# A change to a kernel

A Trainium2 kernel in Tile. Each change is traced through the code before it is run; then its result is given, and at the end why.

## The inputs

From the reference program:

~~~python
kernel_name = 'mk_flamingo_gated_d2_seqx_r4_9e6c19'
~~~

The reference program's inputs, by name, type and shape:

~~~text
x: float32 [4, 512, 256]
ctx_2048: float32 [4, 512, 512]
g_xattn: float32 [2]
g_ffn: float32 [2]
L0_xattn_w_qkv: float32 [768, 256]
L0_xattn_w_proj: float32 [256, 256]
L0_xattn_b_proj: float32 [256]
L0_ffn_Win: float32 [256, 64]
L0_ffn_bin_: float32 [64]
L0_ffn_W1: float32 [64, 16]
L0_ffn_b1: float32 [64, 16]
L0_ffn_W2: float32 [64, 16]
L0_ffn_b2: float32 [64]
L0_ffn_Wout: float32 [64, 256]
L0_ffn_bout: float32 [256]
L1_xattn_Wq: float32 [256, 1024]
L1_xattn_Wkv: float32 [512, 2048]
L1_xattn_null_kv: float32 [2, 64]
L1_xattn_Wout: float32 [1024, 256]
L1_xattn_ln_scale: float32 [256]
L1_xattn_ln_bias: float32 [256]
L1_ffn_Wg: float32 [256, 8]
L1_ffn_bg: float32 [8]
L1_ffn_W1: float32 [8, 256, 1024]
L1_ffn_W2: float32 [8, 1024, 256]
L1_ffn_W3: float32 [8, 256, 1024]
~~~

## The kernel

This version passes the check below.

~~~python
from contextlib import ExitStack
import concourse.bass as bass
import concourse.tile as tile
from concourse import mybir
from concourse.masks import make_identity
from concourse._compat import with_exitstack
FP = mybir.dt.float32
FR = mybir.dt.float32r
BF = mybir.dt.bfloat16
I32 = mybir.dt.int32
AF = mybir.ActivationFunctionType
ALU = mybir.AluOpType
AX = mybir.AxisListType
PSUM = bass.MemoryType.PSUM
DRAM = bass.MemoryType.DRAM
NOSYNC = mybir.DependencyInfo(mybir.DependencyClass.NoSync, mybir.DependencyReason.DATA)
B, N, D, C = 4, 512, 256, 512
NT = B * N
NTILE = NT // 128
QT = N // 128
H = 16
E = 8
XW = 257
NSLOT = (2 * NT - E) // 128 + E
SKEW = 2
STOP = "x4"
class Steps:
    def __init__(self):
        self.at = {}
    def add(self, step, fn):
        self.at.setdefault(step, []).append(fn)
    def spread(self, first, end, fns):
        for i, fn in enumerate(fns):
            self.add(first + i * (end - first) // len(fns), fn)
    def run(self):
        s = min(self.at)
        while s <= max(self.at):
            for fn in self.at.get(s, []):
                fn()
            s += 1
@with_exitstack
def tile_flamingo(ctx: ExitStack, tc: tile.TileContext, a: dict, out: bass.AP):
    nc = tc.nc
    def split(hi, lo, src, eng=None):
        (eng or nc.scalar.copy)(hi, src)
        nc.vector.tensor_tensor(lo, src, hi.bitcast(FP), ALU.subtract)
    def mm3(o, lh, ll, rh, rl, first=True, last=True):
        nc.tensor.matmul(o, lh, rh, start=first, stop=False)
        nc.tensor.matmul(o, lh, rl, start=False, stop=False)
        nc.tensor.matmul(o, ll, rh, start=False, stop=last)
    const = ctx.enter_context(tc.tile_pool(name="const", bufs=1))
    ident = const.tile([128, 128], FP, name="ident")
    make_identity(nc, ident)
    x = const.tile([128, NTILE, D], FP, name="x")
    for b in range(B):
        nc.sync.dma_start(
            x[:, b * QT : (b + 1) * QT, :],
            a["x"][b * N : (b + 1) * N, :].rearrange("(n p) d -> p n d", p=128),
        )
    gates = const.tile([128, 4], FP, name="gates")
    nc.scalar.dma_start(gates[:, 0:2], a["g_xattn"].partition_broadcast(128))
    nc.scalar.dma_start(gates[:, 2:4], a["g_ffn"].partition_broadcast(128))
    gt = const.tile([128, 4], FP, name="gt")
    nc.scalar.activation(gt, gates, AF.Tanh)
    stat = ctx.enter_context(tc.tile_pool(name="stat", bufs=4))
    def layernorm(dsts, srcs, eps):
        n = len(srcs)
        st = stat.tile([128, n, 6], FP, name="bnst")
        mv = stat.tile([128, n, 2], FP, name="bnmv")
        for i, src in enumerate(srcs):
            nc.vector.bn_stats(st[:, i], src)
            nc.vector.bn_aggr(mv[:, i], st[:, i])
        v = stat.tile([128, n], FP, name="bnv")
        y = stat.tile([128, n], FP, name="bny")
        t = stat.tile([128, n], FP, name="bnt")
        nc.vector.tensor_scalar(v, mv[:, :, 1], eps, None, ALU.add)
        rsqrt(y, v, t)
        for i, (dst, src) in enumerate(zip(dsts, srcs)):
            nc.vector.tensor_scalar(dst, src, mv[:, i, 0:1], y[:, i : i + 1], ALU.subtract, ALU.mult)
    def rsqrt(y, v, t):
        nc.vector.tensor_scalar(t.bitcast(I32), v.bitcast(I32), 1, None, ALU.logical_shift_right)
        nc.vector.tensor_scalar(y.bitcast(I32), t.bitcast(I32), -1.0, float(0x5F3759DF), ALU.mult, ALU.add)
        for _ in range(3):
            nc.vector.tensor_tensor(t, y, y, ALU.mult)
            nc.vector.tensor_tensor(t, t, v, ALU.mult)
            nc.vector.tensor_scalar(t, t, -0.5, 1.5, ALU.mult, ALU.add)
            nc.vector.tensor_tensor(y, y, t, ALU.mult)
    iota8 = const.tile([128, 8], FP, name="iota8")
    nc.gpsimd.iota(iota8, [[1, 8]], base=-8, channel_multiplier=0, allow_small_or_imprecise_dtypes=True)
    row8 = const.tile([128, 8], FP, name="row8")
    nc.gpsimd.iota(row8, [[NT, 8]], base=0, channel_multiplier=0, allow_small_or_imprecise_dtypes=True)
    tokid = const.tile([128, NTILE], I32, name="tokid")
    nc.gpsimd.iota(tokid, [[128, NTILE]], base=0, channel_multiplier=1)
    tri = const.tile([128, 128], BF, name="tri")
    nc.gpsimd.memset(tri, 1.0)
    nc.gpsimd.affine_select(tri, tri, [[1, 128]], ALU.is_gt, 0.0, base=0, channel_multiplier=-1)
    onesb = const.tile([128, 128], BF, name="onesb")
    nc.gpsimd.memset(onesb, 1.0)
    count = const.tile([128, 8], FP, name="count")
    nc.gpsimd.memset(count, 0.0)
    psum = ctx.enter_context(ExitStack())
    p_mm = psum.enter_context(tc.tile_pool(name="p_mm", bufs=2, space=PSUM))
    p_s = psum.enter_context(tc.tile_pool(name="p_s", bufs=3, space=PSUM))
    p_st = psum.enter_context(tc.tile_pool(name="p_st", bufs=2, space=PSUM))
    p_av = psum.enter_context(tc.tile_pool(name="p_av", bufs=1, space=PSUM))
    dram = ctx.enter_context(tc.tile_pool(name="dram", bufs=1, space=DRAM))
    pools = ctx.enter_context(ExitStack())
    nvb = const.tile([12, 128], BF, name="nvb")
    ndb = const.tile([12, 128], BF, name="ndb")
    with tc.tile_pool(name="nullp", bufs=1) as npool:
        nvf = npool.tile([12, 128], FP, name="nvf")
        nc.scalar.dma_start(nvf[:, 0:64], a["null_kv"][1].partition_broadcast(12))
        nc.scalar.dma_start(nvf[:, 64:128], a["null_kv"][1].partition_broadcast(12))
        nmask = npool.tile([12, 4, 128], FP, name="nmask")
        nc.scalar.dma_start(nmask, a["nmask"])
        nv3 = npool.tile([12, 3, 128], BF, name="nv3")
        nvr = npool.tile([12, 128], FP, name="nvr")
        nc.vector.tensor_copy(nv3[:, 0], nvf)
        nc.vector.tensor_tensor(nvr, nvf, nv3[:, 0], ALU.subtract)
        nc.vector.tensor_copy(nv3[:, 1], nvr)
        nc.vector.tensor_tensor(nv3[:, 2], nvr, nv3[:, 1], ALU.subtract)
        nvs = npool.tile([12, 3, 128], FP, name="nvs")
        nc.vector.tensor_tensor(nvs, nv3, nmask[:, 0:3], ALU.mult)
        nc.vector.tensor_tensor(nvr, nvs[:, 0], nvs[:, 1], ALU.add)
        nc.vector.tensor_tensor(nvb, nvr, nvs[:, 2], ALU.add)
        nc.vector.tensor_copy(ndb, nmask[:, 3])
    wbig = pools.enter_context(tc.tile_pool(name="wbig", bufs=1))
    work = pools.enter_context(tc.tile_pool(name="work", bufs=2))
    vpool = pools.enter_context(tc.tile_pool(name="vpool", bufs=2))
    av = p_av.tile([128, N], FP, name="av")
    nc.vector.memset(av, 0.0)
    scr = {}
    for b in range(B):
        scr["k0", b] = dram.tile([3, D, 2 * N], BF, name=f"k0_{b}")
        scr["q0", b] = dram.tile([3, D, N], BF, name=f"q0_{b}")
        scr["k1", b] = dram.tile([2, 1024, N], FP, name=f"k1_{b}")
        scr["q1", b] = dram.tile([2, 1024, N], FP, name=f"q1_{b}")
        scr["v1", b] = dram.tile([N, 1024], FP, name=f"v1_{b}")
    xs_d = dram.tile([8 * NT + 128, XW], FP, name="xs_d")
    def load_split(pool, src, k, n, tag):
        w = pool.tile([128, 2, k, n], FR, name=tag)
        for kk in range(k):
            for n0 in range(0, n, N):
                n1 = min(n, n0 + N)
                r = work.tile([128, N], FP, name="raw")
                nc.scalar.dma_start(r[:, : n1 - n0], src[kk * 128 : (kk + 1) * 128, n0:n1])
                split(w[:, 0, kk, n0:n1], w[:, 1, kk, n0:n1], r[:, : n1 - n0], nc.vector.tensor_copy)
        return w[:, 0], w[:, 1]
    def split3(dst, src, scale):
        n = src.shape[-1]
        r1 = work.tile([128, n], FP, name="r1")
        nc.scalar.activation(dst[:, 0, :], src, AF.Copy, scale=scale)
        nc.vector.scalar_tensor_tensor(r1, src, scale, dst[:, 0, :], ALU.mult, ALU.subtract)
        nc.vector.tensor_copy(dst[:, 1, :], r1)
        nc.vector.tensor_tensor(dst[:, 2, :], r1, dst[:, 1, :], ALU.subtract)
    QPART = [0, 0, 1, 1, 0, 2]
    KPART = [0, 1, 0, 1, 2, 0]
    box = {}
    def normT(b):
        def norm():
            xn = box["xn", b] = work.tile([128, QT, D], FP, name="xn", bufs=1)
            layernorm([xn[:, t] for t in range(QT)], [x[:, b * QT + t, :] for t in range(QT)], 1e-5)
        def tr(k):
            if k == 0:
                box["xnT", b] = work.tile([128, 2, 2, N], FR, name="xnT")
            xnT, xn = box["xnT", b], box["xn", b]
            pt = p_mm.tile([128, N], FP, name="mm")
            for t in range(QT):
                nc.tensor.transpose(pt[:, t * 128 : (t + 1) * 128], xn[:, t, k * 128 : (k + 1) * 128], ident)
            split(xnT[:, 0, k, :], xnT[:, 1, k, :], pt)
        return [norm, lambda: tr(0), lambda: tr(1)]
    wq0 = load_split(wbig, a["w_qkvT"], 2, 3 * D, "wA")
    def prep0(b):
        kscr, qscr = scr["k0", b], scr["q0", b]
        def loads():
            v0 = box["v0", b] = vpool.tile([128, 8, H, 17], FP, name="v")
            nc.gpsimd.memset(v0[:, :, :, 16:17], 1.0)
            for c in range(QT):
                nc.sync.dma_start(
                    v0[:, c, :, 0:16],
                    a["ctx"][b, c * 128 : (c + 1) * 128, D : 2 * D].rearrange("p (h d) -> p h d", h=H),
                )
        def ek(k):
            ekt = work.tile([128, N], FP, name="raw")
            nc.sync.dma_start(ekt, a["ctxT"][b, k * 128 : (k + 1) * 128, :])
            parts = work.tile([128, 3, N], BF, name="st2")
            split3(parts, ekt, 1.0)
            nc.gpsimd.dma_start(kscr[:, k * 128 : (k + 1) * 128, 0:N].rearrange("s p n -> p s n"), parts)
        def qk(w, m):
            xnT = box["xnT", b]
            ps = p_mm.tile([128, N], FP, name="mm")
            cols = slice(w * D + m * 128, w * D + (m + 1) * 128)
            for k in range(2):
                mm3(ps, wq0[0][:, k, cols], wq0[1][:, k, cols], xnT[:, 0, k, :], xnT[:, 1, k, :], k == 0, k == 1)
            parts = work.tile([128, 3, N], BF, name="st2")
            split3(parts, ps, 0.25 if w == 0 else 1.0)
            dst = (qscr if w == 0 else kscr)[:, m * 128 : (m + 1) * 128, (0 if w == 0 else N) :]
            nc.gpsimd.dma_start(dst.rearrange("s p n -> p s n"), parts)
        def vv(t):
            xnT = box["xnT", b]
            ps = p_mm.tile([128, D], FP, name="mm")
            tok = slice(t * 128, (t + 1) * 128)
            for k in range(2):
                mm3(ps, xnT[:, 0, k, tok], xnT[:, 1, k, tok], wq0[0][:, k, 2 * D :], wq0[1][:, k, 2 * D :], k == 0, k == 1)
            nc.scalar.copy(box["v0", b][:, QT + t, :, 0:16], ps.rearrange("p (h d) -> p h d", h=H))
        return (
            [loads, *normT(b)]
            + [(lambda w=w, m=m: qk(w, m)) for m in range(2) for w in range(2)]
            + [(lambda k=k: ek(k)) for k in range(2)]
            + [(lambda t=t: vv(t)) for t in range(QT)]
        )
    for f in prep0(0):
        f()
    with ExitStack() as kv:
        kvw = kv.enter_context(tc.tile_pool(name="kvw", bufs=1))
        kvx = kv.enter_context(tc.tile_pool(name="kvx", bufs=5))
        kvs = kv.enter_context(tc.tile_pool(name="kvs", bufs=2))
        wkv = kvw.tile([128, 2, 4, 2048], FR, name="wkv")
        cts = {}
        def ctx_part(b, k):
            r = kvs.tile([128, N], FP, name="ctr")
            nc.sync.dma_start(r, a["ctxT"][b, k * 128 : (k + 1) * 128, :])
            t = kvx.tile([128, 2, N], FR, name="ct")
            split(t[:, 0], t[:, 1], r)
            cts[b, k] = t
        z = kvs.tile([128, XW], FP, name="z", bufs=1)
        nc.gpsimd.memset(z, 0.0)
        nc.gpsimd.iota(z[:, D : D + 1].bitcast(I32), [[0, 1]], base=NT, channel_multiplier=1)
        def fill(i0, i1):
            nc.gpsimd.dma_start(
                xs_d[i0 * 128 : i1 * 128, :].rearrange("(n p) d -> p n d", p=128),
                z[:, None, :].to_broadcast([128, i1 - i0, XW]),
            )
        for k in range(4):
            ctx_part(0, k)
            for half in range(4):
                cols = slice(half * N, half * N + N)
                r = work.tile([128, N], FP, name="raw")
                nc.scalar.dma_start(r, a["Wkv"][k * 128 : (k + 1) * 128, cols])
                split(wkv[:, 0, k, cols], wkv[:, 1, k, cols], r, nc.vector.tensor_copy)
        for b in range(B):
            for m in range(8):
                ps = p_st.tile([128, N], FP, name="st")
                cols = slice(m * 128, (m + 1) * 128)
                for k in range(4):
                    ct = cts[b, k]
                    mm3(ps, wkv[:, 0, k, cols], wkv[:, 1, k, cols], ct[:, 0], ct[:, 1], k == 0, k == 3)
                st = kvs.tile([128, 2, N], FR, name="kst")
                split(st[:, 0], st[:, 1], ps)
                nc.sync.dma_start(scr["k1", b][:, cols, :].rearrange("s p n -> p s n"), st.bitcast(FP))
                at = (b * 8 + m) * 4
                fill(at, at + (4 if at < 8 * NT // 128 - 4 else 5))
            for t in range(QT):
                tok = slice(t * 128, (t + 1) * 128)
                for half in range(2):
                    ps = p_st.tile([128, N], FP, name="st")
                    cols = slice(1024 + half * N, 1024 + half * N + N)
                    for k in range(4):
                        ct = cts[b, k]
                        mm3(ps, ct[:, 0, tok], ct[:, 1, tok], wkv[:, 0, k, cols], wkv[:, 1, k, cols], k == 0, k == 3)
                    st = kvs.tile([128, N], FP, name="vst")
                    nc.scalar.copy(st, ps)
                    nc.sync.dma_start(scr["v1", b][tok, half * N : half * N + N], st)
            if b + 1 < B:
                for k in range(4):
                    ctx_part(b + 1, k)
    wp = pools.enter_context(tc.tile_pool(name="wsmall", bufs=1))
    opool = pools.enter_context(tc.tile_pool(name="ops", bufs=3))
    pp = pools.enter_context(tc.tile_pool(name="pp", bufs=12))
    otp = pools.enter_context(tc.tile_pool(name="ot", bufs=9))
    tmp = pools.enter_context(tc.tile_pool(name="tmp", bufs=2))
    def load(name, src, shape):
        t = wp.tile(shape, FP, name=name)
        nc.scalar.dma_start(t, src)
        return t
    wpr = load("wpr", a["w_projT"].rearrange("(k p) n -> p k n", p=128), [128, 2, D])
    winh, winl = load_split(wp, a["Win"], 2, 64, "win")
    rep = wp.tile([128, 8, 128], FR, name="rep")
    for k in range(2):
        r_ = work.tile([128, N], FP, name="raw")
        nc.scalar.dma_start(r_, a["rep"][:, k * N : (k + 1) * N])
        nc.vector.tensor_copy(rep[:, 4 * k : 4 * k + 4], r_.rearrange("p (i f) -> p i f", f=128))
    w2m = load("w2m", a["w2mask"], [128, 2, 32])
    w2c = load("w2c", a["W2c"], [128, 8])
    w2b = wp.tile([128, 8, 32], FP, name="w2b")
    for i in range(8):
        nc.vector.tensor_scalar(w2b[:, i], w2m[:, i // 4], w2c[:, i : i + 1], None, ALU.mult)
    def gated(name, src, gate):
        t = load(name, src.partition_broadcast(128), [128, D])
        nc.vector.tensor_scalar(t, t, gate, None, ALU.mult)
        return t
    bpr = gated("bpr", a["b_proj"], gt[:, 0:1])
    bou = gated("bou", a["bout"], gt[:, 2:3])
    gsc = gated("gsc", a["ln_scale"], gt[:, 1:2])
    gbi = gated("gbi", a["ln_bias"], gt[:, 1:2])
    bin_ = load("bin", a["bin_"], [64, 1])
    w1c = load("w1c", a["W1c"], [128, 8])
    b1c = load("b1c", a["b1c"], [128, 8])
    b2p = load("b2p", a["b2p"], [128, 1])
    wop = load("wop", a["Woutp"], [128, D])
    wo1 = load("wo1", a["Wout1"].rearrange("(k p) n -> p k n", p=128), [128, 8, D])
    wg = load("wg", a["Wg"].rearrange("(k p) n -> p k n", p=128), [128, 2, 8])
    bg = load("bg", a["bg"].partition_broadcast(128), [128, 8])
    ones64 = wp.tile([128, 64], FP, name="ones64")
    nc.gpsimd.memset(ones64, 1.0)
    nkb = wp.tile([128, 64], FP, name="nkb")
    nc.scalar.dma_start(nkb, a["null_kv"][0].partition_broadcast(128))
    def load_ops0(g):
        b, gg = divmod(g, 4)
        ops = box["ops", g] = opool.tile([98, 12 * N], BF, name="ops")
        qo = box["qo", g] = ops[:, 0 : 4 * N].rearrange("p (h n) -> p h n", h=4)
        ko = box["ko", g] = ops[:, 4 * N :].rearrange("p (h n) -> p h n", h=4)
        nc.gpsimd.memset(ko[96:98], 1.0)
        rows = slice(gg * 64, gg * 64 + 64)
        for i in range(6):
            nc.sync.dma_start(
                qo[i * 16 : i * 16 + 16], scr["q0", b][QPART[i], rows, :].rearrange("(h d) n -> d h n", d=16)
            )
            nc.sync.dma_start(
                ko[i * 16 : i * 16 + 16], scr["k0", b][KPART[i], rows, :].rearrange("(h d) n -> d h n", d=16)
            )
    def max0(g, c):
        qo, ko = box["qo", g], box["ko", g]
        if c == 0:
            box["m2", g] = tmp.tile([128, 4, QT, 2], FP, name="m2")
        m2 = box["m2", g]
        for i in range(4 * c, 4 * c + 4):
            h, t, j = i // 8, i // 2 % 4, i % 2
            ps = p_s.tile([128, N], FP, name="s")
            nc.tensor.matmul(
                ps, qo[0:96, h, t * 128 : (t + 1) * 128], ko[0:96, h, j * N : (j + 1) * N], start=True, stop=True
            )
            nc.vector.tensor_reduce(m2[:, h, t, j : j + 1], ps, AX.X, ALU.max)
        if c == 7:
            mx = tmp.tile([128, 16], FP, name="mx")
            nc.vector.tensor_reduce(mx, m2.rearrange("p h t j -> p (h t) j"), AX.X, ALU.max)
            mb = tmp.tile([128, 16], BF, name="mb")
            nc.vector.tensor_scalar(mb, mx, -1.0, None, ALU.mult)
            mn = tmp.tile([128, 32], FP, name="mn")
            nc.vector.tensor_copy(mn[:, 0:16], mb)
            nc.vector.scalar_tensor_tensor(mn[:, 16:32], mx, -1.0, mb, ALU.mult, ALU.subtract)
            mt = p_mm.tile([32, 128], FP, name="mm")
            nc.tensor.transpose(mt, mn, ident)
            mr = tmp.tile([32, 128], BF, name="mr")
            nc.scalar.copy(mr, mt)
            nc.scalar.dma_start(qo[96:98], mr)
    def exp_into(ps):
        pt = pp.tile([128, N], FP, name="pt")
        nc.scalar.activation(pt, ps, AF.Exp)
        return pt
    def exp0(g, c):
        qo, ko = box["qo", g], box["ko", g]
        pts = []
        for h in range(4):
            ps = p_st.tile([128, N], FP, name="st")
            nc.tensor.matmul(ps, ko[:, h, c * 128 : (c + 1) * 128], qo[:, h, :], start=True, stop=True)
            pts.append(exp_into(ps))
        box["p", g, c] = pts
    def side_by_side(mms):
        first = mms[-1]()
        for mm in mms[:-1]:
            tc.add_manual_dep(mm().ins, first.ins.name, NOSYNC, reason="column tiles side by side")
    def av0(g, c):
        b, gg = divmod(g, 4)
        pts, v0 = box.pop(("p", g, c)), box["v0", b]
        side_by_side([
            lambda h=h: nc.tensor.matmul(
                av[h * 32 : h * 32 + 17, :], v0[:, c, gg * 4 + h, :], pts[h], start=c == 0, stop=c == 7
            )
            for h in range(4)
        ])
        if c < 7:
            return
        if gg % 2 == 0:
            box["o", b, gg // 2] = otp.tile([128, QT, 128], FP, name="ot")
        o = box["o", b, gg // 2]
        sb = pp.tile([128, N], FP, name="pt")
        nc.scalar.copy(sb, av)
        ot = p_mm.tile([128, QT, 4, 32], FP, name="mm")
        for t in range(QT):
            nc.tensor.transpose(ot[:, t].rearrange("p h d -> p (h d)"), sb[:, t * 128 : (t + 1) * 128], ident)
        rd = tmp.tile([128, QT, 4], FP, name="rd")
        nc.vector.reciprocal(rd, ot[:, :, :, 16])
        at = gg % 2 * 64
        nc.vector.tensor_tensor(
            o[:, :, at : at + 64].rearrange("p t (h d) -> p t h d", h=4),
            ot[:, :, :, 0:16],
            rd[:, :, :, None].to_broadcast([128, QT, 4, 16]),
            ALU.mult,
        )
    def add_to_x(b, t, ps, gate, bias):
        xt = x[:, b * QT + t, :]
        xb = work.tile([128, D], FP, name="raw")
        nc.gpsimd.tensor_tensor(xb, xt, bias, ALU.add)
        nc.vector.scalar_tensor_tensor(xt, ps, gate, xb, ALU.mult, ALU.add)
    def tail0(b):
        oT = {}
        def tr(k):
            o = box["o", b, k]
            pt = p_mm.tile([128, N], FP, name="mm")
            for t in range(QT):
                nc.tensor.transpose(pt[:, t * 128 : (t + 1) * 128], o[:, t, :], ident)
            oT[k] = otp.tile([128, N], FP, name="ot")
            nc.scalar.copy(oT[k], pt)
        def proj(t):
            ps = p_mm.tile([128, D], FP, name="mm")
            for k in range(2):
                nc.tensor.matmul(ps, oT[k][:, t * 128 : (t + 1) * 128], wpr[:, k, :], start=k == 0, stop=k == 1)
            add_to_x(b, t, ps, gt[:, 0:1], bpr)
        return [lambda: tr(0), lambda: tr(1)] + [(lambda t=t: proj(t)) for t in range(QT)]
    def ffn0(b):
        hid, lb = {}, {}
        def s():
            xnT = box["xnT", b]
            ss = lb["ss"] = pp.tile([128, N], FR, name="pt")
            ps = p_mm.tile([64, N], FP, name="mm")
            for k in range(2):
                mm3(ps, winh[:, k, :], winl[:, k, :], xnT[:, 0, k, :], xnT[:, 1, k, :], k == 0, k == 1)
            nc.scalar.activation(ss[0:64], ps, AF.Identity, bias=bin_)
            nc.vector.scalar_tensor_tensor(ss[64:128], ps, bin_, ss[0:64].bitcast(FP), ALU.add, ALU.subtract)
        def hidden(i):
            ps = p_mm.tile([128, N], FP, name="mm")
            nc.tensor.matmul(ps, rep[:, i, :], lb["ss"], start=True, stop=True)
            hid[i] = pp.tile([128, N], FP, name="pt")
            nc.scalar.activation(hid[i], ps, AF.Relu, bias=b1c[:, i : i + 1], scale=w1c[:, i : i + 1])
        def gg(r):
            if r == 0:
                lb["g"] = p_mm.tile([128, N], FP, name="mm")
            side_by_side([
                lambda j=j, i=r * 4 + j: nc.tensor.matmul(
                    lb["g"][j * 32 : j * 32 + 32, :], w2b[:, i, :], hid[i], start=r == 0, stop=r == 1
                )
                for j in range(4)
            ])
            if r == 1:
                lb["gs"] = pp.tile([128, N], FP, name="pt")
                nc.scalar.activation(lb["gs"], lb["g"], AF.Identity, bias=b2p)
        def o(t):
            ps = p_mm.tile([128, D], FP, name="mm")
            nc.tensor.matmul(ps, lb["gs"][:, t * 128 : (t + 1) * 128], wop, start=True, stop=True)
            add_to_x(b, t, ps, gt[:, 2:3], bou)
        return (
            normT(b) + [s]
            + [(lambda i=i: hidden(i)) for i in range(4)] + [lambda: gg(0)]
            + [(lambda i=i: hidden(i)) for i in range(4, 8)] + [lambda: gg(1)]
            + [(lambda t=t: o(t)) for t in range(QT)]
        )
    def weights1():
        wq = box["wq1"] = load_split(wbig, a["Wq"], 2, 1024, "wA")
        wn = work.tile([128, 2, H], FP, name="wn", bufs=1)
        for k in range(2):
            for i in range(2):
                pr = work.tile([128, N], FP, name="raw")
                nc.scalar.dma_start(pr, a["Wq"][k * 128 : (k + 1) * 128, i * N : i * N + N])
                v = pr.rearrange("p (h d) -> p h d", h=8)
                nc.gpsimd.tensor_tensor(v, v, nkb[:, None, :].to_broadcast([128, 8, 64]), ALU.mult)
                nc.vector.tensor_reduce(wn[:, k, i * 8 : i * 8 + 8], v, AX.X, ALU.add)
        nc.vector.tensor_scalar(wn, wn, 0.125, None, ALU.mult)
        wns = box["wn"] = wp.tile([128, 2, 2, H], FR, name="wns")
        split(wns[:, 0], wns[:, 1], wn, nc.vector.tensor_copy)
    def prep1(b):
        def q(m):
            wq, xnT = box["wq1"], box["xnT", b]
            ps = p_mm.tile([128, N], FP, name="mm")
            cols = slice(m * 128, (m + 1) * 128)
            for k in range(2):
                mm3(ps, wq[0][:, k, cols], wq[1][:, k, cols], xnT[:, 0, k, :], xnT[:, 1, k, :], k == 0, k == 1)
            st = work.tile([128, 2, N], FR, name="st2")
            nc.scalar.activation(st[:, 0], ps, AF.Copy, scale=0.125)
            nc.vector.scalar_tensor_tensor(st[:, 1], ps, 0.125, st[:, 0].bitcast(FP), ALU.mult, ALU.subtract)
            nc.gpsimd.dma_start(scr["q1", b][:, cols, :].rearrange("s p n -> p s n"), st.bitcast(FP))
        def null():
            xnT, wns = box["xnT", b], box["wn"]
            ps = p_mm.tile([128, QT, H], FP, name="mm")
            for t in range(QT):
                tok = slice(t * 128, (t + 1) * 128)
                for k in range(2):
                    mm3(ps[:, t], xnT[:, 0, k, tok], xnT[:, 1, k, tok], wns[:, 0, k], wns[:, 1, k], k == 0, k == 1)
            sn = box["sn", b] = work.tile([128, H, QT], FP, name="sn")
            nc.vector.tensor_copy(sn.rearrange("p h t -> p t h"), ps)
        return normT(b) + [null] + [(lambda m=m: q(m)) for m in range(8)]
    def load_ops1(p):
        b, pr = divmod(p, 8)
        ops = opool.tile([98, 8, N], FR, name="ops")
        aq, bq, ak, bk = (ops[:, 2 * i : 2 * i + 2] for i in range(4))
        box["ops1", p] = aq, bq, ak, bk
        nc.gpsimd.memset(bk[96:98].bitcast(FP), 1.0)
        rows = slice(pr * 128, pr * 128 + 128)
        qh, ql, kh, kl = (
            scr[w, b][i, rows, :].rearrange("(h d) n -> d h n", d=64) for w in ("q1", "k1") for i in range(2)
        )
        for dst, hi, lo, lo2, which in ((aq, qh, ql[0:32], None, 0), (bq, qh, ql[32:64], None, 0),
                                        (ak, kh, kh[0:32], None, 1), (bk, kl, kh[32:64], None, 1)):
            nc.sync.dma_start(dst[0:64].bitcast(FP), hi)
            nc.sync.dma_start(dst[64:96].bitcast(FP), lo)
        if pr % 4 == 0:
            v = box["v1", b, pr // 4] = vpool.tile([128, 4, N], FP, name="v")
            nc.sync.dma_start(
                v, scr["v1", b][:, pr // 4 * N : pr // 4 * N + N].rearrange("(c p) n -> p c n", p=128)
            )
    def max1(p, c):
        b, pr = divmod(p, 8)
        aq, bq, ak, bk = box["ops1", p]
        if c == 0:
            box["m1", p] = tmp.tile([128, 2, QT], FP, name="m1")
        m1 = box["m1", p]
        for i in range(2 * c, 2 * c + 2):
            h, t = i // 4, i % 4
            ps = p_s.tile([128, N], FP, name="s")
            nc.tensor.matmul(ps, aq[0:96, h, t * 128 : (t + 1) * 128], ak[0:96, h, :], start=True, stop=True)
            nc.vector.tensor_reduce(m1[:, h, t : t + 1], ps, AX.X, ALU.max)
        if c < 3:
            return
        sn = box["sn", b][:, 2 * pr : 2 * pr + 2, :]
        mx = tmp.tile([128, 2, QT], FP, name="mx1")
        nc.vector.tensor_tensor(mx, m1, sn, ALU.max)
        mh = tmp.tile([128, 2, QT], FR, name="mh1")
        nc.vector.tensor_scalar(mh, mx, -1.0, None, ALU.mult)
        mn = tmp.tile([128, 2, 2, QT], FP, name="mn1")
        nc.vector.tensor_copy(mn[:, 0], mh.bitcast(FP))
        nc.vector.scalar_tensor_tensor(mn[:, 1], mx, -1.0, mh.bitcast(FP), ALU.mult, ALU.subtract)
        mt = p_mm.tile([16, 128], FP, name="mm")
        nc.tensor.transpose(mt, mn.rearrange("p l h t -> p (l h t)"), ident)
        mr = tmp.tile([16, 128], FR, name="mr1")
        nc.scalar.copy(mr, mt)
        nc.scalar.dma_start(bq[96:98].bitcast(FP), mr.bitcast(FP))
        pn = tmp.tile([128, 2, QT], FP, name="pn")
        nc.vector.tensor_tensor(pn, sn, mx, ALU.subtract)
        nc.scalar.activation(pn, pn, AF.Exp)
        pb = tmp.tile([128, 3, 2, QT], BF, name="pb")
        pd = tmp.tile([128, 2, QT], FP, name="pd")
        nc.vector.tensor_copy(pb[:, 0], pn)
        nc.vector.tensor_tensor(pd, pn, pb[:, 0], ALU.subtract)
        nc.vector.tensor_copy(pb[:, 1], pd)
        nc.vector.tensor_tensor(pb[:, 2], pd, pb[:, 1], ALU.subtract)
        pr6 = tmp.tile([128, 2, 6, QT], FP, name="pr6")
        for part, (i, n) in enumerate(((0, 3), (3, 2), (5, 1))):
            nc.vector.tensor_copy(pr6[:, :, i : i + n, :], pb[:, part, :, None, :].to_broadcast([128, 2, n, QT]))
        mt = p_mm.tile([48, 128], FP, name="mm")
        nc.tensor.transpose(mt, pr6.rearrange("p h i t -> p (h i t)"), ident)
        nr = tmp.tile([48, 128], BF, name="nr1")
        nc.scalar.copy(nr, mt)
        npb = box["np", p] = tmp.tile([12, N], BF, name="npb")
        nc.scalar.dma_start(npb, nr)
    def exp1(p, c):
        aq, bq, ak, bk = box["ops1", p]
        pts = []
        keys = slice(c * 128, (c + 1) * 128)
        for h in range(2):
            ps = p_st.tile([128, N], FP, name="st")
            nc.tensor.matmul(ps, ak[0:96, h, keys], aq[0:96, h, :], start=True, stop=False)
            nc.tensor.matmul(ps, bk[:, h, keys], bq[:, h, :], start=False, stop=True)
            pts.append(exp_into(ps))
            if c == 0:
                box["acc", p, h] = pts[-1]
            elif c == 1:
                acc = pp.tile([128, N], FP, name="pt")
                nc.gpsimd.tensor_tensor(acc, box["acc", p, h], pts[-1], ALU.add)
                box["acc", p, h] = acc
            else:
                nc.gpsimd.tensor_tensor(acc := box["acc", p, h], acc, pts[-1], ALU.add)
        box["p1", p, c] = pts
    def av1(p, c):
        b, pr = divmod(p, 8)
        if c == 0:
            nc.tensor.matmul(av, nvb, box["np", p], start=True, stop=False)
        pts, v = box.pop(("p1", p, c)), box["v1", b, pr // 4]
        at = pr % 4 * 128
        side_by_side([
            lambda h=h: nc.tensor.matmul(
                av[h * 64 : h * 64 + 64, :], v[:, c, at + h * 64 : at + h * 64 + 64], pts[h], start=False, stop=c == 3
            )
            for h in range(2)
        ])
    def fin1(p):
        den = p_mm.tile([128, N], FP, name="mm")
        nc.tensor.matmul(den, ndb, box["np", p], start=True, stop=False)
        side_by_side([
            lambda h=h: nc.tensor.matmul(
                den[h * 64 : h * 64 + 64, :], ones64, box["acc", p, h], start=False, stop=True
            )
            for h in range(2)
        ])
        rd = pp.tile([128, N], FP, name="pt")
        nc.vector.reciprocal(rd, den)
        o = box["o1", p] = otp.tile([128, N], FP, name="ot")
        nc.vector.tensor_tensor(o, av, rd, ALU.mult)
    def tail1(b):
        def proj(t):
            if t == 0:
                box["y"] = work.tile([128, QT, D], FP, name="xn", bufs=1)
            ps = p_mm.tile([128, D], FP, name="mm")
            for k in range(8):
                nc.tensor.matmul(
                    ps, box["o1", b * 8 + k][:, t * 128 : (t + 1) * 128], wo1[:, k, :], start=k == 0, stop=k == 7
                )
            nc.scalar.copy(box["y"][:, t, :], ps)
        def norm():
            y = box["y"]
            layernorm([y[:, t] for t in range(QT)], [y[:, t] for t in range(QT)], 1e-6)
            for t in range(QT):
                nc.gpsimd.tensor_tensor(y[:, t], y[:, t], gsc, ALU.mult)
                xt = x[:, b * QT + t, :]
                nc.gpsimd.tensor_tensor(xt, xt, gbi, ALU.add)
                nc.vector.tensor_tensor(xt, xt, y[:, t], ALU.add)
        return [(lambda t=t: proj(t)) for t in range(QT)] + [norm]
    def route(b):
        lb = {}
        q4 = [128, QT, E]
        def norm():
            X = lb["X"] = work.tile([128, QT, D], FP, name="xn", bufs=1)
            layernorm([X[:, t] for t in range(QT)], [x[:, b * QT + t, :] for t in range(QT)], 1e-5)
        def tr(k):
            pt = p_mm.tile([128, N], FP, name="mm")
            for t in range(QT):
                nc.tensor.transpose(pt[:, t * 128 : (t + 1) * 128], lb["X"][:, t, k * 128 : (k + 1) * 128], ident)
            lb["XT", k] = pp.tile([128, N], FP, name="pt")
            nc.scalar.copy(lb["XT", k], pt)
        def logits():
            ps = p_mm.tile(q4, FP, name="mm")
            for t in range(QT):
                for k in range(2):
                    nc.tensor.matmul(
                        ps[:, t], lb["XT", k][:, t * 128 : (t + 1) * 128], wg[:, k], start=k == 0, stop=k == 1
                    )
            L = lb["L"] = tmp.tile(q4, FP, name="L", bufs=1)
            nc.vector.tensor_tensor(L, ps, bg[:, None, :].to_broadcast(q4), ALU.add)
        def wide(v):
            return v[:, :, None].to_broadcast(q4)
        def top(i):
            L = lb["L"]
            m = lb["m", i] = tmp.tile([128, QT], FP, name=f"m_{i}", bufs=1)
            nc.vector.tensor_reduce(m, L, AX.X, ALU.max)
            o = lb["o", i] = tmp.tile(q4, FP, name=f"o_{i}", bufs=1)
            r = tmp.tile([128, QT], FP, name="r_", bufs=1)
            nc.vector.tensor_tensor(o, L, wide(m), ALU.is_equal)
            nc.vector.tensor_tensor(o, o, iota8[:, None, :].to_broadcast(q4), ALU.mult)
            nc.vector.tensor_reduce(r, o, AX.X, ALU.min)
            nc.vector.tensor_tensor(o, iota8[:, None, :].to_broadcast(q4), wide(r), ALU.is_equal)
            if i == 0:
                nc.vector.scalar_tensor_tensor(L, o, -3.0e38, L, ALU.mult, ALU.add)
        def weights():
            w0 = lb["w", 0] = tmp.tile([128, QT], FP, name="w_0", bufs=1)
            w1 = lb["w", 1] = tmp.tile([128, QT], FP, name="w_1", bufs=1)
            nc.vector.tensor_tensor(w1, lb["m", 1], lb["m", 0], ALU.subtract)
            nc.scalar.activation(w1, w1, AF.Exp)
            nc.vector.tensor_scalar(w0, w1, 1.0, None, ALU.add)
            nc.vector.reciprocal(w0, w0)
            nc.vector.tensor_tensor(w1, w1, w0, ALU.mult)
        def rank():
            m = tmp.tile(q4, BF, name="msk", bufs=1)
            nc.vector.tensor_tensor(m, lb["o", 0], lb["o", 1], ALU.add)
            ps = p_mm.tile([128, 2, QT, E], FP, name="mm")
            m2 = m.rearrange("p t e -> p (t e)")
            nc.tensor.matmul(ps[:, 0].rearrange("p t e -> p (t e)"), tri, m2, start=True, stop=True)
            nc.tensor.matmul(ps[:, 1].rearrange("p t e -> p (t e)"), onesb, m2, start=True, stop=True)
            pos = lb["pos"] = tmp.tile(q4, FP, name="pos", bufs=1)
            for t in range(QT):
                nc.vector.tensor_tensor(pos[:, t], ps[:, 0, t], count, ALU.add)
                nc.vector.tensor_tensor(count, ps[:, 1, t], count, ALU.add)
            nc.vector.tensor_tensor(pos, pos, row8[:, None, :].to_broadcast(q4), ALU.add)
        def place(i):
            o = lb["o", i]
            pf = tmp.tile([128, QT], FP, name="pf", bufs=1)
            nc.vector.tensor_tensor(o, o, lb["pos"], ALU.mult)
            nc.vector.tensor_reduce(pf, o, AX.X, ALU.add)
            pi = lb["pi", i] = tmp.tile([128, QT], I32, name=f"pi_{i}", bufs=1)
            nc.vector.tensor_copy(pi, pf)
        def send(t, i):
            xr = pp.tile([128, N], FP, name="pt")
            nc.vector.tensor_scalar(xr[:, 0:D], lb["X"][:, t], lb["w", i][:, t : t + 1], None, ALU.mult)
            nc.vector.tensor_copy(xr[:, D : D + 1].bitcast(I32), tokid[:, b * QT + t : b * QT + t + 1])
            nc.gpsimd.indirect_dma_start(
                out=xs_d[:, :], out_offset=bass.IndirectOffsetOnAxis(ap=lb["pi", i][:, t : t + 1], axis=0),
                in_=xr[:, 0:XW], in_offset=None,
            )
        def begin():
            xb = x[:, b * QT : (b + 1) * QT, :]
            nc.vector.scalar_tensor_tensor(xb, lb["X"], gt[:, 3:4], xb, ALU.mult, ALU.add)
            nc.sync.dma_start(out[b * N : (b + 1) * N, :].rearrange("(n p) d -> p n d", p=128), xb)
        return (
            [norm, lambda: tr(0), lambda: tr(1), logits, lambda: top(0), lambda: top(1), rank, weights,
             lambda: place(0), lambda: place(1)]
            + [(lambda t=t, i=i: send(t, i)) for t in range(QT) for i in range(2)]
            + [begin]
        )
    st = Steps()
    G, P = 4 * B, 8 * B
    T1 = 8 * G
    load_ops0(0)
    for b in range(B):
        if b:
            st.add(32 * b - 24, lambda b=b: st.spread(32 * b - 23, 32 * b - 9, prep0(b)))
        e = 32 * b + 40 + SKEW
        st.add(e, lambda b=b, e=e: st.spread(e + 1, e + 6, tail0(b)))
        st.add(e + 6, lambda b=b, e=e: st.spread(e + 7, e + 17, ffn0(b)))
    for g in range(1, G):
        st.add(8 * g - 6, lambda g=g: load_ops0(g))
    for s in range(T1 + 8 + SKEW + 1):
        g, c = divmod(s - 8 - SKEW - 1, 8)
        if 0 <= g < G:
            st.add(s, lambda g=g, c=c: av0(g, c))
        g, c = divmod(s - 8 - SKEW, 8)
        if 0 <= g < G:
            st.add(s, lambda g=g, c=c: exp0(g, c))
        g, c = divmod(s, 8)
        if 0 <= g < G:
            st.add(s, lambda g=g, c=c: max0(g, c))
    st.add(32 * (B - 1) - 8, weights1)
    D1 = 6
    for b in range(B):
        at = T1 + 32 * b - 26
        if b == B - 1:
            at = max(at, 32 * b + 40 + SKEW + 18)
        st.add(at, lambda b=b, at=at: st.spread(at + 1, at + 18, prep1(b)))
    for p in range(P):
        st.add(T1 + D1 + 4 * p - 3, lambda p=p: load_ops1(p))
    for s in range(4 * P + 16):
        t = T1 + D1 + s
        p, c = divmod(s - 4 - SKEW - 1, 4)
        if 0 <= p < P:
            st.add(t, lambda p=p, c=c: av1(p, c))
            if c == 3:
                st.add(t, lambda p=p: fin1(p))
                if p % 8 == 7:
                    st.add(t, lambda b=p // 8, t=t: st.spread(t + 1, t + 6, tail1(b)))
                    st.add(t + 6, lambda b=p // 8, t=t: st.spread(t + 7, t + 15, route(b)))
        p, c = divmod(s - 4 - SKEW, 4)
        if 0 <= p < P:
            st.add(t, lambda p=p, c=c: exp1(p, c))
        p, c = divmod(s, 4)
        if 0 <= p < P:
            st.add(t, lambda p=p, c=c: max1(p, c))
    st.run()
    pools.close()
    psum.close()
    slot = ctx.enter_context(tc.tile_pool(name="slot", bufs=1))
    wraw = ctx.enter_context(tc.tile_pool(name="wraw", bufs=6))
    wsp = ctx.enter_context(tc.tile_pool(name="wsp", bufs=5))
    hp = ctx.enter_context(tc.tile_pool(name="hp", bufs=2))
    p_h = ctx.enter_context(tc.tile_pool(name="p_h", bufs=4, space=PSUM))
    p_t = ctx.enter_context(tc.tile_pool(name="p_t", bufs=2, space=PSUM))
    p_y = ctx.enter_context(tc.tile_pool(name="p_y", bufs=2, space=PSUM))
    s8 = [1, NSLOT, E]
    tl = slot.tile([1, E], FP, name="tl")
    ti = slot.tile([1, E], I32, name="ti")
    end = slot.tile([1, E], FP, name="end")
    beg = slot.tile([1, E], FP, name="beg")
    nc.vector.tensor_scalar(tl, count[0:1], 127.0, None, ALU.add)
    nc.vector.tensor_copy(ti, tl)
    nc.vector.tensor_scalar(ti, ti, 7, None, ALU.arith_shift_right)
    nc.vector.tensor_copy(tl, ti)
    nc.vector.tensor_copy(end, tl)
    for e in range(1, E):
        nc.vector.tensor_tensor(end[:, e : e + 1], end[:, e : e + 1], end[:, e - 1 : e], ALU.add)
    nc.vector.tensor_tensor(beg, end, tl, ALU.subtract)
    si = slot.tile(s8, FP, name="si")
    nc.gpsimd.iota(si, [[1, NSLOT], [0, E]], base=0, channel_multiplier=0, allow_small_or_imprecise_dtypes=True)
    after = slot.tile(s8, FP, name="after")
    inn = slot.tile(s8, FP, name="inn")
    nc.vector.tensor_tensor(after, si, end[:, None, :].to_broadcast(s8), ALU.is_ge)
    nc.vector.tensor_tensor(inn, si, beg[:, None, :].to_broadcast(s8), ALU.is_ge)
    nc.vector.tensor_tensor(inn, inn, after, ALU.subtract)
    nc.vector.tensor_tensor(si, si, beg[:, None, :].to_broadcast(s8), ALU.subtract)
    nc.vector.tensor_scalar(si, si, 128.0, None, ALU.mult)
    nc.vector.tensor_tensor(si, si, row8[0:1, None, :].to_broadcast(s8), ALU.add)
    nc.vector.tensor_tensor(si, si, inn, ALU.mult)
    sf = slot.tile([1, 2, NSLOT], FP, name="sf")
    nc.vector.tensor_reduce(sf[:, 0], after, AX.X, ALU.add)
    nc.vector.tensor_scalar(sf[:, 0], sf[:, 0], float(E - 1), None, ALU.min)
    nc.vector.tensor_reduce(sf[:, 1], si, AX.X, ALU.add)
    nc.vector.scalar_tensor_tensor(
        sf[:, 1], after[:, :, E - 1], float(E * NT), sf[:, 1], ALU.mult, ALU.add
    )
    sidx = slot.tile([1, 2, NSLOT], I32, name="sidx")
    nc.vector.tensor_copy(sidx, sf)
    def weights(s):
        e = nc.sync.value_load(sidx[0:1, 0, s : s + 1], min_val=0, max_val=E - 1)
        ws = []
        for i, (name, n) in enumerate((("W1", 1024), ("W3", 1024), ("W2", D))):
            r = wraw.tile([128, 2048], FP, name="wr")
            nc.sync.dma_start(
                r.rearrange("p (k n) -> p k n", n=n),
                a[name][bass.ds(e, 1)].rearrange("e (k p) n -> p (e k) n", p=128),
            )
            w = wsp.tile([128, 2, 2048], FR, name="w")
            nc.scalar.copy(w[:, 0], r)
            (nc.gpsimd if i == 2 else nc.vector).tensor_tensor(w[:, 1], r, w[:, 0].bitcast(FP), ALU.subtract)
            ws.append(w.rearrange("p l (k n) -> p l k n", n=n))
        return ws
    def rows(s):
        r0 = nc.sync.value_load(sidx[0:1, 1, s : s + 1], min_val=0, max_val=E * NT)
        xt = hp.tile([128, XW], FP, name="xt", bufs=3)
        nc.sync.dma_start(xt, xs_d[bass.ds(r0, 128), :])
        pt = p_t.tile([128, 2, 128], FP, name="t")
        for k in range(2):
            nc.tensor.transpose(pt[:, k], xt[:, k * 128 : (k + 1) * 128], ident)
        xT = hp.tile([128, 2, 2, 128], FR, name="xT")
        split(xT[:, 0], xT[:, 1], pt)
        return xt, xT
    def halves(xT, ws):
        hs = []
        for j in range(2):
            cols = slice(j * N, j * N + N)
            ps = []
            for w in ws[:2]:
                p = p_h.tile([128, N], FP, name="h")
                for k in range(2):
                    mm3(p, xT[:, 0, k], xT[:, 1, k], w[:, 0, k, cols], w[:, 1, k, cols], k == 0, k == 1)
                ps.append(p)
            g = hp.tile([128, N], FP, name="g")
            nc.scalar.activation(g, ps[0], AF.Silu)
            h = hp.tile([128, N], FP, name="hh")
            nc.vector.tensor_tensor(h, g, ps[1], ALU.mult)
            hs.append(h)
        return hs
    def outs(xt, hs, w2):
        y = p_y.tile([128, D], FP, name="y")
        for j in range(2):
            pt = p_t.tile([128, 4, 128], FP, name="t")
            for i in range(4):
                nc.tensor.transpose(pt[:, i], hs[j][:, i * 128 : (i + 1) * 128], ident)
            hT = hp.tile([128, 2, 4, 128], FR, name="hT")
            split(hT[:, 0], hT[:, 1], pt)
            for i in range(4):
                k = j * 4 + i
                mm3(y, hT[:, 0, i], hT[:, 1, i], w2[:, 0, k], w2[:, 1, k], k == 0, k == 7)
        ys = hp.tile([128, D], FP, name="ys")
        nc.scalar.activation(ys, y, AF.Copy, scale=gt[:, 3:4])
        nc.gpsimd.indirect_dma_start(
            out=out[:, :], out_offset=bass.IndirectOffsetOnAxis(ap=xt[:, D : D + 1].bitcast(I32), axis=0),
            in_=ys, in_offset=None, compute_op=ALU.add,
        )
    prev = None
    for s in range(NSLOT):
        ws = weights(s)
        xt, xT = rows(s)
        hs = halves(xT, ws)
        if prev:
            outs(*prev)
        prev = xt, hs, ws[2]
    outs(*prev)
def layout(inputs):
    import numpy as np
    i = {k: np.asarray(v) for k, v in inputs.items()}
    f = np.float32
    m = np.arange(1024) // 16
    rep = (np.arange(128)[:, None] % 64 == m[None, :]).astype(f)
    p = np.arange(128)
    w2mask = np.stack([np.arange(32)[None, :] == 8 * r + p[:, None] // 16 for r in range(2)], 1).astype(f)
    mm = np.arange(64)
    row = (mm // 8) % 4 * 32 + mm // 32 * 8 + mm % 8
    woutp = np.zeros((128, D), f)
    woutp[row] = i["L0_ffn_Wout"]
    b2p = np.zeros((128, 1), f)
    b2p[row, 0] = i["L0_ffn_b2"]
    nk = np.array([0, 1, 2, 0, 1, 0])
    nmask = np.zeros((2, 6, 4, 2, 64), f)
    for h in range(2):
        for c in range(6):
            nmask[h, c, nk[c], h] = 1
            nmask[h, c, 3, h] = nk[c] == 0
    nmask = nmask.reshape(12, 4, 128)
    return {
        "x": i["x"].reshape(NT, D),
        "ctx": i["ctx_2048"],
        "ctxT": i["ctx_2048"].transpose(0, 2, 1),
        "g_xattn": i["g_xattn"],
        "g_ffn": i["g_ffn"],
        "w_qkvT": i["L0_xattn_w_qkv"].T,
        "w_projT": i["L0_xattn_w_proj"].T,
        "b_proj": i["L0_xattn_b_proj"],
        "Win": i["L0_ffn_Win"],
        "bin_": i["L0_ffn_bin_"].reshape(64, 1),
        "W1c": i["L0_ffn_W1"].reshape(8, 128).T,
        "b1c": i["L0_ffn_b1"].reshape(8, 128).T,
        "W2c": i["L0_ffn_W2"].reshape(8, 128).T,
        "rep": rep,
        "w2mask": w2mask,
        "b2p": b2p,
        "Woutp": woutp,
        "bout": i["L0_ffn_bout"],
        "Wq": i["L1_xattn_Wq"],
        "Wkv": i["L1_xattn_Wkv"],
        "null_kv": i["L1_xattn_null_kv"],
        "nmask": nmask,
        "Wout1": i["L1_xattn_Wout"],
        "ln_scale": i["L1_xattn_ln_scale"],
        "ln_bias": i["L1_xattn_ln_bias"],
        "Wg": i["L1_ffn_Wg"],
        "bg": i["L1_ffn_bg"],
        "W1": i["L1_ffn_W1"],
        "W2": i["L1_ffn_W2"],
        "W3": i["L1_ffn_W3"],
    }
def kernel(**inputs):
    import numpy as np
    import concourse.bacc as bacc
    from concourse.bass_utils import run_bass_kernel_spmd
    nc = bacc.Bacc("TRN2", target_bir_lowering=False, num_devices=1)
    arrays, aps = {}, {}
    for name, v in layout(inputs).items():
        v = np.ascontiguousarray(v)
        arrays[f"in_{name}_dram"] = v
        aps[name] = nc.dram_tensor(
            f"in_{name}_dram", v.shape, mybir.dt.from_np(v.dtype), kind="ExternalInput"
        ).ap()
    o = nc.dram_tensor("out_0_dram", (NT + 128, D), FP, kind="ExternalOutput").ap()
    with tile.TileContext(nc) as tc:
        tile_flamingo(tc, aps, o)
    r = run_bass_kernel_spmd(nc, [arrays], core_ids=[0])
    return r.results[0]["out_0_dram"][:NT].reshape(B, N, D)
~~~

## The check

Each version is built for the chip and then run in the instruction-level simulator with its race detector on. The run must end, and the outputs must be finite and agree with the reference within bounds. A version can fail by a data race, a semaphore race, a deadlock, NaN or inf, wrong values, a read of memory that it has not written, or a refusal by the build. The simulator fills memory that was never written with NaN and refuses most reads of bytes that still belong to an earlier tile. Tile gives a tile its slot at its first write; tiles of one tag take their slots in the order in which the code first writes them, while other ready work may be reordered; a deadlock over slots is found when the kernel is built. The race detector takes semaphore waits and drains, with what follows from them, as order. Queue order serves between TensorE's matmuls and transposes, except in the row-tile case below; on another engine it does not order a compute instruction's write after an earlier compute instruction's read, whatever the distance. It also counts as data races, when nothing orders them, two engines on one PSUM bank and 32-partition quadrant, reads included; two matmuls from different row tiles of one tiling mode into one bank and quadrant; and two Pool instructions in which different Q7 cores both read or both write the same 16 partitions, the cores being counted from each operand's start partition. A wait on an engine's compute instruction covers its earlier compute instructions. Most reads of SBUF or PSUM bytes last written under another tensor's name are refused, padding included.

## Change 1, to the kernel above

~~~diff
--- before.py
+++ after.py
@@ -99,9 +99,9 @@
     count = const.tile([128, 8], FP, name="count")
     nc.gpsimd.memset(count, 0.0)
     psum = ctx.enter_context(ExitStack())
-    p_mm = psum.enter_context(tc.tile_pool(name="p_mm", bufs=2, space=PSUM))
+    p_mm = psum.enter_context(tc.tile_pool(name="p_mm", bufs=1, space=PSUM))
     p_s = psum.enter_context(tc.tile_pool(name="p_s", bufs=3, space=PSUM))
-    p_st = psum.enter_context(tc.tile_pool(name="p_st", bufs=2, space=PSUM))
+    p_st = psum.enter_context(tc.tile_pool(name="p_st", bufs=3, space=PSUM))
     p_av = psum.enter_context(tc.tile_pool(name="p_av", bufs=1, space=PSUM))
     dram = ctx.enter_context(tc.tile_pool(name="dram", bufs=1, space=DRAM))
     pools = ctx.enter_context(ExitStack())
~~~

### Trace

1. The diff has two effective lines.
   - `p_mm` goes from `bufs=2` to `bufs=1`. Its only tag is "mm", shared by every `name="mm"` tile: projections, transposes, `lb["g"]`, `den`, `mt`.
   - `p_st` goes from `bufs=2` to `bufs=3`. Its tag is "st", used in the wkv section, `exp0` and `exp1`.
   - No shape, index or instruction changes.

2. Is there space? Before: 2 + 3 + 2 + 1 = 8 banks. After: 1 + 3 + 3 + 1 = 8 banks. Each tile is at most 512 fp32 = 2 KiB, one bank, and the Trainium skill's PSUM page gives 8 banks per partition. The later pools `p_h`, `p_t`, `p_y` open after `psum.close()` and are untouched. Space closes.

3. Does the third "st" slot harm anything? Each `ps` in `exp0` is written by one matmul and read by `exp_into`. In `exp1` two matmuls write it before `exp_into`. In the wkv section `split` or `nc.scalar.copy` ends it. Another slot only relaxes the reuse wait, and each tile keeps its own bank. This closes.

4. "mm" with one slot requires that no "mm" tile stays open across the first write of another that its last reader depends on. The simple users come first.
   - `tr(k)` in `normT`: four transposes, then `split(..., pt)` reads it. Closed within the function.
   - `qk`, `vv`, `q`, `null`: matmuls, then one evacuation. Closed within the function.
   - `max0` at c == 7: `mt`, then `nc.scalar.copy(mr, mt)`. Closed.
   - `av0` at c == 7: `ot` is read by `reciprocal` and `tensor_tensor` into `o`, with no other "mm" between.
   - `max1` at c == 3: the first `mt` is read by `nc.scalar.copy(mr, mt)` before the second `mt` is written, and nothing feeding that copy needs the second.
   - `fin1`: `den` ends at `nc.vector.reciprocal(rd, den)`. `tail1`, `route`: each `ps`/`pt` is evacuated in its function.
   All of these only serialize.

5. `ffn0` differs. In `gg(0)`: `lb["g"] = p_mm.tile([128, N], FP, name="mm")`, then four matmuls with `start=r == 0`, so the slot is taken at r == 0. The last accessor is `nc.scalar.activation(lb["gs"], lb["g"], ...)`, under `if r == 1`. The returned list places `hidden(4)` to `hidden(7)` between `gg(0)` and `gg(1)`, and each does `ps = p_mm.tile([128, N], FP, name="mm")`. Does `g` really need them before it can be released?

6. By hand for b = 0: e = 0 + 40 + 2 = 42, so `ffn0(0)` is spread from 49 to 59. It has 3 + 1 + 4 + 1 + 4 + 1 + 4 = 18 functions at step 49 + i*10//18.
   - `gg(0)`, i = 8: step 53.
   - `hidden(4)`, i = 9: step 54. `hidden(7)`, i = 12: step 55.
   - `gg(1)`, i = 13: step 56.
   `g` is therefore open over steps 53 to 56.

7. What else wants "mm" there? `prep0(2)` is spread over 41 to 55, 14 functions, one per step: `vv(2)` at 53, `vv(3)` at 54. It was appended at step 40, ahead of the `ffn0` entries appended at step 48, so `vv(3)` is the first "mm" write after `gg(0)`. `max0(6, 7)` at step 55 adds its `mt`.

8. The dependency chain: `vv(3)`'s `ps` waits for the only slot, held by `g`. `g` is released after the `gs` activation. That activation reads the results of `gg(1)`'s matmuls, whose moving operands are `hid[4..7]`. `hid[4]` comes from `nc.scalar.activation(hid[i], ps, AF.Relu, ...)` on `hidden(4)`'s `ps`, itself a tile of "mm" that is first written after `g` and `vv(3)`. The loop is closed: g needs hid[4], hid[4] needs the slot, the slot needs g released.

9. Could reordering avoid it? `hidden(4)` might be hoisted ahead of `gg(0)`, but tiles of one tag are first written in code order, so `g` precedes it. With two slots `g` sat in one while the rest cycled through the other, which explains the earlier version. Could "pt" matter? `pp` keeps 12 buffers and is not needed for the cycle.

10. Forecast: step 5's long-lived accumulator with one "mm" slot gives a slot cycle certain on every schedule, first met at step 54 of the schedule for batch 0. It would be found when the kernel is built, ahead of any data or value check. No race or space fault was found beside it. The expected result is a deadlock.

Verdict before the run: it deadlocks (chance of passing: 2 in 100).

### Result

The version deadlocked.

~~~text
DeadlockException: Deadlock detected!
Tile v_4635 (needed by I-4636, InstMemset from kernel.py::177) is waiting for a slot of tag 'v' (without tag= or offset=, a tile's tag is its name) of pool 'vpool' (bufs=2); all of that tag's slots are held by v_1822, v_3142.
Tile ops_4043 (needed by I-4044, InstMemset from kernel.py::313) is waiting for a slot of tag 'ops' (without tag= or offset=, a tile's tag is its name) of pool 'ops' (bufs=3); all of that tag's slots are held by ops_2848, ops_3148, ops_3633.
Tile raw_4040 (needed by I-4041, InstTensorTensor from kernel.py::394) is waiting for a slot of tag 'raw' (without tag= or offset=, a tile's tag is its name) of pool 'work' (bufs=2); all of that tag's slots are held by raw_3998, raw_4035.
Tile mm_3889 (needed by I-3890, InstMatmult from kernel.py::48) is waiting for a slot of tag 'mm' (without tag= or offset=, a tile's tag is its name) of pool 'p_mm' (bufs=1); all of that tag's slots are held by mm_3852.
Tile st_3921 (needed by I-3922, InstMatmult from kernel.py::356) is waiting for a slot of tag 'st' (without tag= or offset=, a tile's tag is its name) of pool 'p_st' (bufs=3); all of that tag's slots are held by st_3909, st_3913, st_3917.
If the tiles on a line above must be live at the same time, raise bufs= for their tag or give some of them another tag.
  line 909, in kernel: with tile.TileContext(nc) as tc:
~~~

## Trying a fix

Step 8 found this cycle. In the message's "mm" line, mm_3889, needed by matmul I-3890 at kernel.py::48, fits `vv(3)`; the sole slot's holder mm_3852 is likely `g`. The repair tried here takes `g` out of "mm"; the third "st" slot can carry it.

~~~diff
--- before.py
+++ after.py
@@ -426,5 +426,5 @@
         def gg(r):
             if r == 0:
-                lb["g"] = p_mm.tile([128, N], FP, name="mm")
+                lb["g"] = p_st.tile([128, N], FP, name="st")
             side_by_side([
                 lambda j=j, i=r * 4 + j: nc.tensor.matmul(
~~~

Every remaining "mm" tile is evacuated before the next is written in code order, so one slot suffices. `g` holds one of three "st" slots from `gg(0)` to `gg(1)`, leaving two for `exp0`, whose tiles each end at their exponential. Banks stay at 8 and the instructions keep their operand shapes and order. The main risk is a second fault hidden by the deadlock, such as a race in the new schedule; it weighs little. Chance of passing: 93 in 100.

The patched version passed the check.

The pass confirms that `g` was what closed the cycle. The patch cures the fault for the check, though it was not run on a chip. It gives up part of the change: while `g` is open, two "st" slots rotate. "leaving two for `exp0`" fits batches 0 to 2; `ffn0(3)` starts at step 145, after `exp0` ends at 137, so there `exp1` uses them. An untested alternative is tag "s" of `p_s`, also three slots.

## Why change 1 failed

A tile whose last reader depends on later first writes of its own tag needs a slot beyond those that the later writes use, so one slot can never serve it. The rule follows from Tile granting one tag's slots in code order, and the deadlocked run agrees.

On a chip. The build stops while the instructions are being ordered, so no program exists and nothing reaches a chip.

The trace in hindsight. The forecast was right, by the real cause. Steps 5 to 8 decided it, and their step numbers agree on a recount. Step 7's prediction that `vv(3)` is the first to wait fits the message, whose waiting matmul lies inside `mm3`. Step 9 holds: reordering could not escape the cycle. Step 3's finding that each "st" tile is read out right after its own matmuls is also what let the patched version lend `g` one of their slots. The trace named no second fault, and the pass showed none.

To carry over. When a change takes a tag down to one slot, look for a tile whose last reader depends on later tiles of the same tag, such as an accumulator left open across several scheduled calls.
